# A change to a kernel

A Trainium2 kernel in raw Bass. Each change is traced through the code before it is run; then its result is given, and at the end why.

## The inputs

From the reference program:

~~~python
kernel_name = 'mk_conv_preact_d2_conv_nchw32_r2_8fecf5'
~~~

The reference program's inputs, by name, type and shape:

~~~text
x: float32 [8, 32, 192, 192]
L0_conv_w_off: float32 [64, 32, 3, 3]
L0_conv_b_off: float32 [64]
L0_conv_w_dcn: float32 [32, 32, 3, 3]
L0_conv_b_dcn: float32 [32]
L1_conv_w1: float32 [32, 64]
L1_conv_b1: float32 [64]
L1_conv_w2: float32 [64, 288]
L1_conv_b2: float32 [288]
~~~

## The kernel

This version passes the check below. Parts that the changes do not touch are left out, as marked.

~~~python
from contextlib import ExitStack
import numpy as np
import concourse.bass as bass
from concourse import mybir
F32 = mybir.dt.float32
BF16 = mybir.dt.bfloat16
U16 = mybir.dt.uint16
ALU = mybir.AluOpType
ACT = mybir.ActivationFunctionType
P = 128
C = 32
G = P // C
B, H, W = 8, 192, 192
HW = H * W
WP = W + 2
NB = 4
CHUNKS = H // (G * NB)
TOTAL = B * CHUNKS
HALF = NB // 2
N = NB * W
BLOCKS = H // G
HID = 64
EPS = 1e-5
CNT = HW // G
STILES = 8
SW = HW // G // STILES
XS, SS, YS, HS = 3, 3, 17, 4
ABOVE, MID, BELOW = 0, 1, 2
BANK = 512
Q = 2
CQ = C // Q
PAIRS = W // 2
PW = PAIRS + 2
OW = PAIRS + 1
DCN_STEP = 3
DW_STEP = 19
LAST = TOTAL - 1
TAIL = TOTAL - DW_STEP
TAPS = Q * 2 * 2 * 2
K_AVG, K_EYE, K_CEN = slice(0, P), slice(P, P + CQ), slice(P + CQ, P + CQ + TAPS)
K_SIGN = slice(P + CQ + TAPS, P + CQ + TAPS + 1)
K_ALL = P + CQ + TAPS + 1
# ... lines 43 to 50 stand in the diff
    return 3 + (n % CHUNKS in (0, CHUNKS - 1))
def s_dmas(n):
    return 2 + (n % CHUNKS % SS == 0) + 2 * (n % CHUNKS == CHUNKS - 1)
def r_dmas(n):
    return 1
def h_dmas(n):
    return 3 if n % CHUNKS == CHUNKS - 1 or n % YS == YS - 1 else 2
# ... lines 58 to 63 stand in the diff
    b, j = divmod(n, CHUNKS)
    return PADDED * b + (min(j, 2) + 1 if j < CHUNKS - 1 else PADDED)
def small_order():
    order = [("xm", 0), ("ob", 0)]
    for b in range(B + 1):
        if b:
            order += [("ym", b - 1), ("hid", b - 1), ("tap", b - 1), ("wb", b - 1)]
        if b + 1 < B:
# ... lines 72 to 78 stand in the diff
        def sem(name):
            return ctx.enter_context(nc.semaphore(name))
        xv = [sb(f"xv{s}", [P, 3, NB, WP]) for s in range(XS)]
        nb = [sb(f"nb{s}", [P, 3, NB, W]) for s in range(2)]
        du = [sb(f"du{s}", [P, NB, W]) for s in range(2)]
        dv = [sb(f"dv{s}", [P, NB, W]) for s in range(2)]
# ... lines 85 to 88 left out
        yr = sb("yr", [P, YS * NB, Q, PW])
        yh = sb("yh", [P, HS * NB, Q, PW])
        yf = sb("yf", [P, 2, Q, PW])
        ypad = [sb(f"ypad{s}", [P, Q, PW]) for s in range(2)]
        ot = [sb(f"ot{s}", [P, NB, Q, OW]) for s in range(2)]
        st = [sb(f"st{s}", [P, SW]) for s in range(2)]
# ... lines 95 to 108 left out
        w1r = sb("w1r", [P, Q, P])
        w2r = sb("w2r", [P, TAPS // 2, P])
        b2r = sb("b2r", [P, TAPS])
        b1c = sb("b1c", [P, 1])
# ... lines 113 to 115 left out
        zero = sb("zero", [P, 2 * WP])
        xs1 = sb("xs1", [P, STILES])
        xs2 = sb("xs2", [P, STILES])
        ys1 = [sb(f"ys1{s}", [P, Q, CHUNKS]) for s in range(2)]
        ys2 = [sb(f"ys2{s}", [P, CHUNKS]) for s in range(2)]
        xn = sb("xn", [P, 16])
        yn = sb("yn", [P, 16])
        half = sb("half", [P, 1])
        pv = sb("pv", [P, B])
        npiv = sb("npiv", [P, B])
        mx = [sb(f"mx{s}", [P, 1]) for s in range(2)]
        nmx = [sb(f"nmx{s}", [P, 1]) for s in range(2)]
        mvx = sb("mvx", [P, 2])
        rx = sb("rx", [P, 1])
        mvy = sb("mvy", [P, 2])
        ry = sb("ry", [P, 1])
        my_neg = sb("my_neg", [P, 1])
# ... lines 133 to 138 stand in the diff
        ob = [sb(f"ob{s}", [P, 2]) for s in range(2)]
        db = [sb(f"db{s}", [P, Q]) for s in range(2)]
        wb = sb("wb", [P, Q])
        z = ctx.enter_context(nc.psum_tensor("z", [P, 2, 2, BANK], F32))
        dc = ctx.enter_context(nc.psum_tensor("dc", [P, Q, BANK], F32))
        dw = ctx.enter_context(nc.psum_tensor("dw", [P, BANK], F32))
        sm = ctx.enter_context(nc.psum_tensor("sm", [P, BANK], F32))
# ... lines 146 to 148 left out
        cleared = sem("cleared")
        first_in = [sem(f"first_in{i}") for i in range(STILES)]
# ... lines 151 to 153 left out
        r_in = [sem(f"r_in{s}") for s in range(YS)]
        s_sh = [sem(f"s_sh{s}") for s in range(SS)]
        se_in = [sem(f"se_in{s}") for s in range(2)]
        y_sh = [sem(f"y_sh{s}") for s in range(HS)]
# ... lines 158 to 166 left out
        y_row = sem("y_row")
# ... lines 168 to 178 left out
        dcn_mm = sem("dcn_mm")
        y_done = sem("y_done")
        y_sq = sem("y_sq")
        dw_mm = sem("dw_mm")
        o_done = sem("o_done")
        small = sem("small")
        small_rd = sem("small_rd")
        x_tot = sem("x_tot")
        y_tot = sem("y_tot")
        x_step = sem("x_step")
        y_step = sem("y_step")
# ... lines 190 to 199 left out
        def wait(eng, s, value):
            if value > 0:
                eng.wait_ge(s, value)
# ... lines 203 to 206 left out
        def y_at(n):
            return n % YS * NB
# ... lines 209 to 218 left out
        def _(sp):
            def x_load(n):
                b, j = divmod(n, CHUNKS)
                k = j * NB
                wait(sp, x_free, n - XS + 1)
                v, done = xv[n % XS], x_in[n % XS]
                for view in range(3):
                    line, k0, k1 = P * k + C * (view - 1), 0, NB
                    if j == 0 and view == ABOVE:
                        sp.dma_start(v[C:P, view, 0, 1:W + 1], lines[b, 0:P - C, :]).then_inc(done, 16)
                        k0 = 1
                    if j == CHUNKS - 1 and view == BELOW:
                        sp.dma_start(v[0:P - C, view, NB - 1, 1:W + 1],
                                     lines[b, H * C - P + C:H * C, :]).then_inc(done, 16)
                        k1 = NB - 1
                    sp.dma_start(v[:, view, k0:k1, 1:W + 1],
                                 blocks_of(b, line + P * k0, k1 - k0)).then_inc(done, 16)
            def st_load(b, i):
                wait(sp, st_used, b * STILES + i - 1)
# ... lines 238 to 250 stand in the diff
                sp.wait_ge(sampled, n + 1)
                sp.wait_ge(s_pads, SS * b + min(j + 1, SS))
                wait(sp, dcn_mm, 2 * (n - 2))
                lo, hi = slice(0, P // 2), slice(P // 2, P)
                sp.dma_start(sh[lo, k:k + NB, :], sr[hi, k:k + NB, :]).then_inc(done, 16)
                if j == 0:
                    sp.dma_start(se[hi, b % 2, :], sr[lo, k, :]).then_inc(se_in[b % 2], 16)
                    sp.dma_start(fe[2 * C:3 * C, b % 2, :], sr[0:C, k, :]).then_inc(done, 16)
                    sp.dma_start(sh[hi, k:k + NB - 1, :], sr[lo, k + 1:k + NB, :]).then_inc(done, 16)
                elif k == 0:
                    sp.dma_start(sh[hi, SS * NB - 1, :], sr[lo, 0, :]).then_inc(done, 16)
                    sp.dma_start(sh[hi, 0:NB - 1, :], sr[lo, 1:NB, :]).then_inc(done, 16)
                else:
                    sp.dma_start(sh[hi, k - 1:k + NB - 1, :], sr[lo, k:k + NB, :]).then_inc(done, 16)
                if j == CHUNKS - 1:
                    sp.wait_ge(se_in[b % 2], 16 * (b // 2 + 1))
                    sp.dma_start(sh[hi, k + NB - 1, :], se[hi, b % 2, :]).then_inc(done, 16)
                    sp.dma_start(fe[C:2 * C, b % 2, :], sr[P - C:P, k + NB - 1, :]).then_inc(done, 16)
            def y_shift(n):
# ... lines 270 to 272 left out
                if j == 0:
                    sp.wait_ge(y_row, y_rows(b + 1))
                    wait(sp, e_in[b % 2], EDGES * 16 * (b // 2))
                    sp.dma_start(yf[hi, b % 2], yr[lo, k]).then_inc(f_in[b % 2], 16)
                if n != LAST:
                    wait(sp, dw_mm, Q * (n - HS + 1))
                sp.dma_start(to[lo], yr[hi, k:k + NB]).then_inc(done, 16)
                if j == CHUNKS - 1:
                    sp.wait_ge(f_in[b % 2], 16 * (b // 2 + 1))
                    sp.dma_start(to[hi, 0:NB - 1], yr[lo, k + 1:k + NB]).then_inc(done, 16)
                    sp.dma_start(to[hi, NB - 1], yf[hi, b % 2]).then_inc(done, 16)
                elif n % YS == YS - 1:
                    sp.dma_start(to[hi, 0:NB - 1], yr[lo, k + 1:k + NB]).then_inc(done, 16)
                    sp.dma_start(to[hi, NB - 1], yr[lo, 0]).then_inc(done, 16)
                else:
                    sp.dma_start(to[hi], yr[lo, k + 1:k + NB + 1]).then_inc(done, 16)
            def store(n):
                b, j = divmod(n, CHUNKS)
                sp.wait_ge(o_done, 2 * (n + 1))
                sp.dma_start(out[b, :, NB * j:NB * j + NB], ot[n % 2][:]).then_inc(o_out[n % 2], 16)
            sp.dma_start(pv[:], pivots).then_inc(pv_in, 16)
            for i in range(STILES):
                sp.dma_start(first_tile(yr, i), planes[0, i]).then_inc(first_in[i], 16)
            x_load(0)
            x_load(1)
            for i in range(TOTAL):
                b, o = divmod(i, CHUNKS)
                if 0 <= i - DW_STEP - 1:
                    store(i - DW_STEP - 1)
                for n in (i - DW_STEP + 1, i - DW_STEP + 2):
                    if 0 <= n < TOTAL and (n % CHUNKS == 0) == (n == i - DW_STEP + 1):
                        y_shift(n)
                if i:
# ... lines 306 to 323 stand in the diff
            store(TOTAL - CHUNKS - 3)
            y_shift(TOTAL - CHUNKS)
            y_shift(LAST)
            for n in range(TOTAL - CHUNKS + 1, LAST):
                y_shift(n)
                store(n - 3)
            for n in range(LAST - 3, TOTAL):
                store(n)
            for s in range(2):
                sp.wait_ge(o_out[s], 16 * TOTAL // 2)
        @block.tensor
        def _(pe):
            halves = (slice(0, 2 * C), slice(2 * C, P))
            def conv(acc, weights, whole, moved):
                for kx in range(3):
                    for m, view in zip(halves, (whole, moved)):
                        last = nc.tensor.matmul(acc[m], weights[:, kx, :], view[:, :, kx:kx + W],
                                                start=kx == 0, stop=kx == 2)
                return last
            def offsets(n, i):
                b, j = divmod(n, CHUNKS)
                v = xv[n % XS]
                if i == 0:
                    pe.wait_ge(x_in[n % XS], ring(n, XS, x_dmas))
# ... lines 348 to 350 left out
                wait(pe, z_read, 2 * (n - 1) + i + 1)
                for h in range(2):
                    k = slice(HALF * h, HALF * h + HALF)
                    last = conv(z[:, i, h, 0:HALF * W], wos[b % 2][:, i], v[:, ABOVE, k, :], v[:, BELOW, k, :])
                last.then_inc(off_mm, 1)
            def deform(n, q):
                b, j = divmod(n, CHUNKS)
                k = s_at(n)
                if q == 0:
                    if j == 0:
                        pe.wait_ge(wd_ok, b + 1)
                    pe.wait_ge(s_sh[n % SS], ring(n, SS, s_dmas))
                    if j < CHUNKS - 1:
                        pe.wait_ge(s_sh[(n + 1) % SS], ring(n + 1, SS, s_dmas))
# ... lines 365 to 367 left out
                wait(pe, y_done, Q * (n - 1) + q + 1)
                weights = wds[b % 2]
                whole, moved = sr[:, k:k + NB], sh[:, k:k + NB]
                for kx in range(3):
                    for r, view in enumerate((whole, moved)):
                        for h in range(2):
# ... lines 374 to 377 left out
                            last = nc.tensor.matmul(dc[m, q, 0:NB * PAIRS], weights[:, kx, q], view[:, :, cols],
                                                    start=first, stop=final)
                if j == CHUNKS - 1:
                    n3 = (NB - 1) * PAIRS
                    for kx in range(3):
                        for h in range(2):
                            m = slice(C * (2 + h), C * (2 + h) + C)
                            last = nc.tensor.matmul(dc[m, q, n3:n3 + PAIRS], wde[:, kx, q],
                                                    fe[:, b % 2, kx + h:kx + h + W - 1:2], start=False, stop=kx == 2)
                last.then_inc(dcn_mm, 1)
            def depthwise(n, q):
                b, j = divmod(n, CHUNKS)
                if q == 0:
                    if j == 0:
                        pe.wait_ge(wy_ok, b + 1)
                    if n == LAST:
                        pe.wait_ge(y_end, 16 * h_dmas(n))
                    else:
                        pe.wait_ge(y_sh[n % HS], ring(n, HS, h_dmas))
                    if j == CHUNKS - 1:
                        pe.wait_ge(e_in[b % 2], 16 * EDGES * (b // 2 + 1))
                if n < TAIL:
                    wait(pe, o_done, Q * n + q)
                elif n < TAIL + 2:
                    pe.wait_ge(z_read, 2 * LAST + n - TAIL + 1)
# ... lines 403 to 405 left out
                for t in range(2):
                    for m, view in zip(halves, (yr[:, k:k + NB, q], late(n)[:, :, q])):
                        last = nc.tensor.matmul(acc[m], wy[b % 2][:, q, t], view[:, :, t:t + OW],
                                                start=t == 0, stop=t == 1)
                last.then_inc(dw_mm, 1)
            def small_turn(what, b):
                wait(pe, small_rd, SMALL[what, b])
            def average(what, b, col, src):
                small_turn(what, b)
                nc.tensor.matmul(sm[:, col:col + src.shape[1]], kc[:, K_AVG], src, start=True, stop=True)\
                    .then_inc(small, 1)
            def x_mean(b):
                pe.wait_ge(x_tot, b + 1)
                average("xm", b, C_XM, xn[:, SUMS])
            def idle_products(count):
                for _ in range(count):
                    nc.tensor.matmul(z[:, 0, 0, 0:HALF * W], zero[:, 0:P], zero[:, 0:HALF * W], start=True, stop=True)
            def x_biases(b):
                pe.wait_ge(mr_ok, 2 * b + 1)
                small_turn("ob", b)
                mean = mr[b % 2][:]
                for i in range(2):
                    for m in halves:
                        nc.tensor.matmul(sm[m, C_OB + i:C_OB + i + 1], wo_sum[:, i], mean, start=True, stop=True)
                for q in range(Q):
                    for g in range(G):
                        last = nc.tensor.matmul(sm[C * g:C * g + C, C_DB + q:C_DB + q + 1], wd_sum[:, q], mean,
                                                start=True, stop=True)
                last.then_inc(small, 1)
            def y_means(b):
# ... lines 436 to 449 stand in the diff
                    last = nc.tensor.matmul(sm[:, C_TAP + t:C_TAP + TAPS:TAPS // 2], w2r[:, t, :], hid[:],
                                            start=True, stop=True)
                last.then_inc(small, 1)
            def y_bias(b):
                pe.wait_ge(wy_ok, b + 1)
                small_turn("wb", b)
                for q in range(Q):
                    for t in range(2):
                        for m in halves:
# ... lines 459 to 465 stand in the diff
            x_mean(0)
            idle_products(2)
            x_biases(0)
            for i in range(TOTAL):
                b, o = divmod(i, CHUNKS)
                c, d = i - DW_STEP, i - DCN_STEP
# ... lines 472 to 517 left out
        def _(act):
            def offset(n, i):
# ... lines 520 to 523 left out
                wait(act, sampled, n - 1)
# ... lines 525 to 537 left out
            def sides(n):
                s, v = n % 2, xv[n % XS]
                act.wait_ge(x_in[n % XS], ring(n, XS, x_dmas))
                act.wait_ge(pads, pads_set(n))
                wait(act, sampled, n - 1)
                nc.scalar.activation(nb[s][:, :, :, 1:W], v[:, :, :, 1:W], ACT.Copy)
                nc.scalar.activation(nb[s][:, :, :, 0:1], v[:, :, :, 2:3], ACT.Copy).then_inc(sided, 1)
            def mirror_row(n):
# ... lines 546 to 548 left out
                kw = dict(func=ACT.Identity, bias=half[q]) if top else dict(func=ACT.Copy)
                nc.scalar.activation(out=mv[n % 2][q, k, :], in_=zero[q, 0:W], **kw).then_inc(mirror, 1)
            def finish(n, h):
                act.wait_ge(dw_mm, 2 * n + h + 1)
                if h == 0:
                    wait(act, o_out[n % 2], 16 * (n // 2))
                nc.scalar.activation(ot[n % 2][:, :, h], dw_bank(n, h).rearrange("p (k w) -> p k w", w=OW),
                                     ACT.Identity, bias=wb[:, h:h + 1]).then_inc(o_done, 1)
            def x_sums(b, i):
                s = i % 2
                act.wait_ge(st_in[s], (b - 1) * (16 * STILES // 2) + 16 * (i // 2 + 1))
                nc.scalar.activation(st[s][:], st[s][:], ACT.Identity, bias=npiv[:, b:b + 1],
                                     accum_out=xs1[:, i:i + 1]).then_inc(centred, 1)
# ... lines 562 to 571 stand in the diff
                    .then_inc(y_sq, 1)
            def totals(first, second, to_first, to_second, signal):
                nc.scalar.activation(first, first, ACT.Identity, scale=1.0 / CNT, accum_out=to_first)
                nc.scalar.activation(second, second, ACT.Identity, scale=1.0 / CNT,
                                     accum_out=to_second).then_inc(signal, 1)
            def x_totals(b):
                act.wait_ge(st_used, (b + 1) * STILES)
                totals(xs1[:], xs2[:], xn[:, 0:1], xn[:, 1:2], x_tot)
            def y_totals(b):
                act.wait_ge(y_sq, (b + 1) * CHUNKS)
                sums = ys1[b % 2]
                nc.scalar.activation(yj[:, 0:Q], sums[:], ACT.Identity, scale=1.0 / CNT, accum_out=yn[:, 0:1])
                for q in range(Q):
                    nc.scalar.activation(yj[:, Q + q], sums[:, q], ACT.Identity, scale=Q / CNT,
                                         accum_out=ymq[:, q:q + 1])
                nc.scalar.activation(ys2[b % 2][:], ys2[b % 2][:], ACT.Identity, scale=1.0 / CNT,
                                     accum_out=yn[:, 1:2]).then_inc(y_tot, 1)
            def read(what, b, dst, src, func=ACT.Identity, **kw):
                act.wait_ge(small, SMALL[what, b] + 1)
                nc.scalar.activation(dst, src, func, **kw).then_inc(small_rd, 1)
            def hidden_read(b):
                act.wait_ge(small, SMALL["hid", b] + 1)
                for half_of, m in enumerate((slice(0, HID), slice(HID, P))):
                    last = nc.scalar.activation(hid[m, half_of:half_of + 1], sm[m, C_HID:C_HID + 1], ACT.Relu,
                                                bias=b1c[m], scale=1.0 / (2 * G))
                last.then_inc(small_rd, 1)
            def off_bias(b):
                act.wait_ge(small, SMALL["ob", b] + 1)
                nc.scalar.activation(ob[b % 2][:, 0:1], sm[:, C_OB:C_OB + 1], ACT.Identity, bias=bo[:, 0:1],
                                     scale=0.5)
                nc.scalar.activation(ob[b % 2][:, 1:2], sm[:, C_OB + 1:C_OB + 2], ACT.Identity,
                                     bias=bo[:, 1:2], scale=0.5)
                for q in range(Q):
                    last = nc.scalar.activation(db[b % 2][:, q:q + 1], sm[:, C_DB + q:C_DB + q + 1], ACT.Identity,
                                                bias=bd[:, q:q + 1])
                last.then_inc(small_rd, 1)
                act.wait_ge(small_rd, SMALL["ob", b] + 1)
            act.wait_ge(piv, 1)
            for i in range(STILES):
                act.wait_ge(first_in[i], 16)
                wait(act, st_used, i - 1)
                nc.scalar.activation(first_tile(yh, i % 2), first_tile(yr, i), ACT.Square, bias=npiv[:, 0:1],
                                     accum_out=xs2[:, i:i + 1]).then_inc(st_used, 1)
            act.wait_ge(first_sum, STILES)
            x_totals(0)
            act.wait_ge(loaded, LOADED)
            nc.scalar.activation(bo[:], bo[:], ACT.Copy, scale=0.5).then_inc(bo_half, 1)
            act.wait_ge(bo_half, 1)
            read("xm", 0, mvx[:], sm[:, C_XM:C_XM + 2])
            sides(0)
            off_bias(0)
# ... lines 623 to 628 stand in the diff
                        x_totals(b + 1)
                if b and o == 4:
                    read("ym", b - 1, mvy[:], sm[:, C_YM:C_YM + 2])
                if b and o == 5:
                    hidden_read(b - 1)
                if b and o == 6:
                    read("tap", b - 1, tapr[:], sm[:, C_TAP:C_TAP + TAPS])
                if b + 1 < B and o == 10:
                    read("xm", b + 1, mvx[:], sm[:, C_XM:C_XM + 2])
                if b and o == 0:
# ... lines 639 to 645 stand in the diff
                offset(i, 0)
                side(i, 0)
                size(i, 0)
                offset(i, 1)
                side(i, 1)
                size(i, 1)
                if c >= 0:
                    finish(c, 1)
                if e >= 0:
                    y_square(e)
                if b and o == 3:
                    y_totals(b - 1)
                if i + 1 < TOTAL:
                    sides(i + 1)
# ... lines 660 to 670 stand in the diff
            finish_both(TAIL + 3)
            read("ym", B - 1, mvy[:], sm[:, C_YM:C_YM + 2])
            finish_both(TAIL + 4)
            hidden_read(B - 1)
            finish_both(TAIL + 5)
# ... lines 676 to 682 stand in the diff
        @block.vector
        def _(dve):
            def select(n):
                b, j = divmod(n, CHUNKS)
                s, v, q = n % 2, xv[n % XS], nb[n % 2]
                at = n * LERPS
                dve.wait_ge(sided, n + 1)
                dve.wait_ge(prepped, 4 * n + 1)
                m3 = mu[s][:].bitcast(U16).unsqueeze(1).to_broadcast([P, 3, NB, W])
                nc.vector.copy_predicated(q[:, :, :, 1:W - 1], m3[:, :, :, 1:W - 1],
                                          v[:, :, :, 3:W + 1]).then_inc(lerp, 1)
                m1 = mv[s][:].bitcast(U16)
                dve.wait_ge(prepped, 4 * n + 3)
                if j in (0, CHUNKS - 1):
                    dve.wait_ge(mirror, 2 * b + 1 + (j > 0))
                dve.wait_ge(lerp, at + 1)
                nc.vector.copy_predicated(v[:, ABOVE, :, 1:W + 1], m1, v[:, BELOW, :, 1:W + 1]).then_inc(lerp, 1)
                nc.vector.copy_predicated(q[:, ABOVE], m1, q[:, BELOW]).then_inc(lerp, 1)
            def blend(n):
                s, v, q, k = n % 2, xv[n % XS], nb[n % 2], s_at(n)
                at = n * LERPS
                two, own = q[:, ABOVE:MID + 1], v[:, ABOVE:MID + 1, :, 1:W + 1]
                u2 = du[s][:].unsqueeze(1).to_broadcast([P, 2, NB, W])
                dve.wait_ge(lerp, at + 3)
                nc.vector.tensor_tensor(two, two, own, ALU.subtract).then_inc(lerp, 1)
                dve.wait_ge(lerp, at + 4)
                dve.wait_ge(prepped, 4 * n + 4)
                nc.vector.tensor_tensor(two, two, u2, ALU.mult).then_inc(lerp, 1)
                dve.wait_ge(lerp, at + 5)
                nc.vector.tensor_tensor(two, two, own, ALU.add).then_inc(x_free, 1)
                dve.wait_ge(x_free, n + 1)
                nc.vector.tensor_tensor(q[:, ABOVE], q[:, ABOVE], q[:, MID], ALU.subtract).then_inc(lerp, 1)
                dve.wait_ge(lerp, at + 6)
                nc.vector.tensor_tensor(q[:, ABOVE], q[:, ABOVE], dv[s][:], ALU.mult).then_inc(lerp, 1)
                wait(dve, dcn_mm, 2 * (n - 2))
                if n >= SS:
                    dve.wait_ge(s_sh[n % SS], ring(n - SS, SS, s_dmas))
# ... lines 720 to 739 stand in the diff
                wait(dve, first_sum, i)
                nc.vector.scalar_tensor_tensor(
                    out=st[0][:], in0=first_tile(yr, i), scalar=npiv[:, 0:1],
                    in1=zero[:, 0:1].to_broadcast([P, SW]), op0=ALU.add, op1=ALU.add,
                    accum_out=xs1[:, i:i + 1]).then_inc(first_sum, 1)
            dve.wait_ge(x_step, 2)
            top, v, m = slice(0, C), xv[0], mx[0]
            nc.vector.tensor_scalar(v[top, ABOVE, 0, 1:W + 1], zero[top, 0:W], m[top], None, ALU.add)\
                .then_inc(x_row, 1)
            dve.wait_ge(x_row, 1)
            for view in (ABOVE, BELOW):
                last = nc.vector.tensor_scalar(v[:, view, :, 0:WP:WP - 1],
                                               zero[:, 0:2 * NB].rearrange("p (k e) -> p k e", e=2), m[:], None,
                                               ALU.add)
            last.then_inc(pads, 1)
# ... lines 755 to 770 stand in the diff
            def x_norm(b):
                at = b * X_STEPS
                mean = mvx[:, 0:1]
                pool.wait_ge(small_rd, SMALL["xm", b] + 1)
                tt(mx[b % 2][:], mean, npiv[:, b:b + 1], ALU.subtract).then_inc(x_step, 1)
                tt(nmx[b % 2][:], npiv[:, b:b + 1], mean, ALU.subtract).then_inc(x_step, 1)
                tt(xn[:, M_SQ], mean, mean, ALU.mult).then_inc(x_step, 1)
                pool.wait_ge(x_step, at + 3)
                tt(xn[:, V_ALL], mvx[:, 1:2], xn[:, M_SQ], ALU.subtract).then_inc(x_step, 1)
                pool.wait_ge(x_step, at + 4)
# ... lines 781 to 787 stand in the diff
                if b >= 2:
                    pool.wait_ge(off_mm, 2 * CHUNKS * (b - 1))
                if b:
                    ts(wos[b % 2][:], wo[:], rx[:], None, ALU.mult).then_inc(wo_ok, 1)
                if b >= 2:
                    pool.wait_ge(dcn_mm, 2 * CHUNKS * (b - 1))
                ts(wds[b % 2][:], wd[:], rx[:], None, ALU.mult).then_inc(wd_ok, 1)
            def edge_weights(b):
                wait(pool, dcn_mm, Q * CHUNKS * b)
                pool.wait_ge(mr_ok, 2 * b + 2)
                ts(wde[:], wdc[:], rxs[:], None, ALU.mult).then_inc(we_ok, 1)
                pool.wait_ge(we_ok, b + 1)
            def set_pads(n):
                b, j = divmod(n, CHUNKS)
                v, m = xv[n % XS], mx[b % 2]
                wait(pool, off_mm, 2 * (n - XS + 1))
                if j in (0, CHUNKS - 1):
                    wait(pool, x_free, n - XS + 1)
                    if j > 0 and b + 1 < B:
                        pool.wait_ge(x_step, X_STEPS * (b + 2))
# ... lines 808 to 810 left out
                    ts(v[q, view, k, 1:W + 1], zero[q, 0:W], m[q], None, ALU.add).then_inc(x_row, 1)
# ... lines 812 to 815 left out
                for view in (ABOVE, BELOW):
                    last = ts(v[:, view, :, 0:WP:WP - 1],
                              zero[:, 0:2 * NB].rearrange("p (k e) -> p k e", e=2), m[:], None, ALU.add)
                last.then_inc(pads, 1)
            def set_s_pads(n):
                b = n // CHUNKS
                k = s_at(n)
                wait(pool, dcn_mm, 2 * (n - SS + 1))
                ts(sr[:, k:k + NB, 0:WP:WP - 1], zero[:, 0:2 * NB].rearrange("p (k e) -> p k e", e=2),
                   mx[b % 2][:], None, ALU.add).then_inc(s_pads, 1)
            def set_edges(b):
                if b >= 2:
                    pool.wait_ge(dcn_mm, Q * CHUNKS * (b - 1))
                pool.wait_ge(pads, pads_set(CHUNKS * b + 2))
                for at, q in enumerate((slice(0, C), slice(P - C, P))):
                    ts(fe[q, b % 2, :], zero[q, 0:WP], mx[b % 2][q], None, ALU.add).then_inc(h_pads, 1)
                    pool.wait_ge(h_pads, 2 * b + at + 1)
# ... lines 833 to 841 stand in the diff
                ts(yn[:, V_EPS], yn[:, V_ALL], EPS, None, ALU.add).then_inc(y_step, 1)
                pool.wait_ge(y_step, at + 4)
                tt(ry[:], yn[:, V_EPS], half[:], ALU.pow).then_inc(y_step, 1)
# ... lines 845 to 851 stand in the diff
                if y_at(last) < y_at(first):
                    runs = [(y_at(first), YS * NB), (0, y_at(last) + NB)]
# ... lines 854 to 862 stand in the diff
                k, to = y_at(n) + NB - 1, late(n)
                pool.wait_ge(y_row, y_rows(b + 1))
                if n == LAST:
                    pool.wait_ge(y_end, 16 * h_dmas(n))
                else:
                    pool.wait_ge(y_sh[n % HS], ring(n, HS, h_dmas))
                for p0 in (P - 3 * CQ, P - CQ):
                    pool.dma_start(yr[p0:p0 + CQ, k], ypad[b % 2][p0:p0 + CQ]).then_inc(e_in[b % 2], 16)
                for p0 in (0, C):
                    pool.dma_start(to[p0:p0 + CQ, NB - 1], ypad[b % 2][p0:p0 + CQ]).then_inc(e_in[b % 2], 16)
            def y_weights(b):
# ... lines 874 to 897 stand in the diff
            pool.wait_ge(w_sums, 2)
            tt(wo_sum[:], wo_sum[:], wo[:, :, 2], ALU.add).then_inc(w_sums, 1)
            tt(wd_sum[:], wd_sum[:], wd[:, 2], ALU.add).then_inc(w_sums, 1)
            pool.wait_ge(w_sums, 4)
            x_norm(0)
            x_weights(0)
# ... lines 904 to 909 stand in the diff
                    set_pads(i + 2)
                if o == 0:
                    set_edges(b)
# ... lines 913 to 919 stand in the diff
                    set_y_pads(b - 1)
                if b >= 2 and o == 5:
                    set_y_edges(b - 2)
                if b and o == 6:
                    y_weights(b - 1)
                if o == 6:
                    edge_weights(b)
                if b + 1 < B and o == 10:
                    x_norm(b + 1)
                if o == 10:
                    set_pads(i + 1)
                if b + 1 < B and o == 11:
# ... lines 932 to 937 stand in the diff
            y_weights(B - 1)
            set_y_edges(B - 1)
def finish_out(got):
    got = np.asarray(got).reshape(B, 2, 2, 2, CQ, BLOCKS, Q, OW)
    image = np.empty((B, CQ, Q, BLOCKS, 2, 2, PAIRS, 2), got.dtype)
    for h in range(2):
        image[..., h] = got[:, :, 1 - h, ..., h:h + PAIRS].transpose(0, 3, 5, 4, 1, 2, 6)
    return np.roll(image.reshape(B, C, H, W), 2, axis=2)
def kernel(x, L0_conv_w_off, L0_conv_b_off, L0_conv_w_dcn, L0_conv_b_dcn, L1_conv_w1, L1_conv_b1,
# ... lines 947 to 949 left out
    p = np.arange(P)
    pc = p % CQ
    pr, ph, po = p // (2 * C), p // C % 2, p // CQ % 2
    order = np.arange(C).reshape(CQ, Q).T.reshape(C)
    consts = np.zeros((P, K_ALL), np.float32)
# ... lines 955 to 957 left out
    asc = np.ascontiguousarray
# ... lines 959 to 965 left out
    w2 = np.zeros((2, HID, TAPS // 2, P), chan_w2.dtype)
    b2 = np.zeros((P, TAPS), chan_b2.dtype)
    for at, (q, t, h, o) in enumerate(np.ndindex(Q, 2, 2, 2)):
        ky, kx = 2 * pr + po - o, 2 * t + ph - h
        on = (ky >= 0) & (ky <= 2) & (kx >= 0) & (kx <= 2)
        c = Q * pc + q
        w2[q, :, at % (TAPS // 2), on] = chan_w2[:, c[on], ky[on], kx[on]].T
        b2[on, at] = chan_b2[c[on], ky[on], kx[on]]
        consts[:, P + CQ + at] = (ky == 1) & (kx == 1)
    xc = asc(np.asarray(x)[:, order])
    w_dcn = bands(asc(L0_conv_w_dcn)[order][:, order].transpose(2, 1, 3, 0))
    w_edge = np.zeros((G, C, 3, Q, 2, CQ), np.float32)
    by_row = w_dcn.reshape(G, C, 3, 2, Q, CQ)
    w_edge[2, ..., 0, :] = w_edge[3, ..., 0, :] = by_row[2, ..., 0, :, :]
    w_edge[1, ..., 1, :] = w_edge[0, ..., 1, :] = by_row[1, ..., 1, :, :]
    rows = np.roll(np.asarray(x), -1, axis=2).reshape(B, CQ, Q, CHUNKS, NB, 2, 2, PAIRS, 2)
    xr = np.zeros((B, CHUNKS, 2, 2, 2, CQ, NB, Q, PW), np.float32)
    xr[..., 1:PAIRS + 1] = rows.transpose(0, 3, 5, 8, 6, 1, 4, 2, 7)
    arrays = {
        "x": asc(xc.transpose(0, 2, 1, 3)),
        "planes": asc(xc.reshape(B, C, G, STILES, SW).transpose(0, 3, 2, 1, 4)).reshape(B, STILES, P, SW),
        "w_off": bands(asc(L0_conv_w_off).reshape(C, 2, C, 3, 3)[order][:, :, order].transpose(3, 2, 1, 4, 0)),
        "b_off": asc(np.tile(asc(L0_conv_b_off).reshape(C, 2)[order], (G, 1))),
        "w_dcn": asc(w_dcn.reshape(P, 3, 2, Q, CQ).transpose(0, 1, 3, 2, 4)).reshape(P, 3, Q, C),
        "b_dcn": asc(asc(L0_conv_b_dcn).reshape(CQ, Q)[pc]),
        "w1": asc(np.tile(asc(L1_conv_w1).reshape(CQ, Q, HID)[pc], (1, 1, 2))),
        "b1": asc(np.tile(asc(L1_conv_b1), 2)).reshape(P, 1),
        "w2": w2.reshape(P, TAPS // 2, P),
        "b2": b2,
        "consts": consts,
# ... lines 996 to 1001 stand in the diff
    args = [nc.dram_tensor(name, a.shape, mybir.dt.from_np(a.dtype), kind="ExternalInput").ap()
            for name, a in maps.items()]
    out = nc.dram_tensor("out", (B, P, BLOCKS, Q, OW), F32, kind="ExternalOutput").ap()
    block_kernel(nc, *args, out)
    got = run_bass_kernel_spmd(nc, [maps], core_ids=[0]).results[0]["out"]
    return finish_out(got)
~~~

## The check

Each version is built for the chip and then run in the instruction-level simulator with its race detector on. The run must end, and the outputs must be finite and agree with the reference within bounds. A version can fail by a data race, a semaphore race, a deadlock, NaN or inf, wrong values, a read of memory that it has not written, or a refusal by the build. The simulator fills memory that was never written with NaN and refuses most reads of bytes that still belong to an earlier tile.

## Change 1, to the kernel above

~~~diff
--- before.py
+++ after.py
@@ -43,8 +43,8 @@
 SUMS, M_REL, M_SQ, V_ALL, V_EPS = slice(0, 2), *(slice(i, i + 1) for i in range(2, 6))
 C_XM, C_OB, C_DB, C_YM, C_HID, C_TAP, C_WB = 0, 2, 4, 6, 8, 9, 9 + TAPS
 BANDS = [(g, o) for o in range(2) for g in range(G) if 0 <= g - o <= 2]
-LOADED, LOADED_LATE = 16 * 6, 16 * 4
-X_STEPS, Y_STEPS = 6, 10
+LOADED, LOADED_LATE = 16 * 6, 16 * 5
+X_STEPS, Y_STEPS = 7, 11
 LERPS = 7
 PADDED = 4
 def x_dmas(n):
@@ -58,6 +58,7 @@
 def ring(n, slots, dmas):
     return 16 * sum(dmas(m) for m in range(n % slots, n + 1, slots))
 EDGES = 4
+STAGED = -(-STILES * SW // (Q * PW))
 def y_rows(b):
     return sum(2 + (CHUNKS * m % YS > (CHUNKS * m + CHUNKS - 1) % YS) for m in range(b))
 def pads_set(n):
@@ -72,7 +73,7 @@
             order += [("xm", b + 1), ("ob", b + 1)]
     return {key: i for i, key in enumerate(order)}
 SMALL = small_order()
-def block_kernel(nc, x, planes, w_off, b_off, w_dcn, b_dcn, w1, b1, w2, b2, consts, xr, w_edge, pivots, out):
+def block_kernel(nc, x, planes, w_off, b_off, w_dcn, b_dcn, w1, b1, w2, b2, consts, xr, w_edge, pivots, w1x, out):
     with ExitStack() as ctx:
         def sb(name, shape, dt=F32):
             return ctx.enter_context(nc.sbuf_tensor(name, shape, dt))
@@ -133,6 +134,10 @@
         yj = sb("yj", [P, 2 * Q, CHUNKS])
         ymq = sb("ymq", [P, Q])
         pooled = sb("pooled", [P, Q])
+        pooled_x = sb("pooled_x", [P, 1])
+        xdev = [sb(f"xdev{s}", [P, 1]) for s in range(2)]
+        my = sb("my", [P, 1])
+        w1xr = sb("w1xr", [P, P])
         hid = sb("hid", [P, 2])
         tapr = sb("tapr", [P, TAPS])
         tap = sb("tap", [P, TAPS])
@@ -238,13 +243,6 @@
                 if b == 1 and i == 0:
                     sp.wait_ge(first_sum, STILES)
                 sp.dma_start(st[i % 2][:], planes[b, i]).then_inc(st_in[i % 2], 16)
-            def residual(n):
-                b, j = divmod(n, CHUNKS)
-                k = y_at(n)
-                wait(sp, dw_mm, Q * (n - YS + 1))
-                if n >= YS:
-                    sp.wait_ge(y_sh[(n - YS) % HS], ring(n - YS, HS, h_dmas))
-                sp.dma_start(yr[:, k:k + NB], xr[b, j]).then_inc(r_in[n % YS], 16)
             def s_shift(n):
                 b, j = divmod(n, CHUNKS)
                 k, done = s_at(n), s_sh[n % SS]
@@ -306,18 +304,13 @@
                     s_shift(i - 1)
                 if i + 2 < TOTAL:
                     x_load(i + 2)
-                if 0 <= i - DCN_STEP:
-                    residual(i - DCN_STEP)
                 if b + 1 < B and o < STILES:
                     st_load(b + 1, o)
             y_shift(TAIL + 2)
-            residual(LAST - 2)
             store(TAIL - 1)
-            residual(LAST - 1)
             y_shift(TAIL + 3)
             store(TAIL)
             s_shift(LAST)
-            residual(LAST)
             for n in range(TAIL + 4, TOTAL - CHUNKS):
                 y_shift(n)
                 store(n - 3)
@@ -436,14 +429,14 @@
                 pe.wait_ge(y_tot, b + 1)
                 average("ym", b, C_YM, yn[:, 0:2])
             def hidden(b):
-                pe.wait_ge(y_step, Y_STEPS * b + 7)
+                pe.wait_ge(y_step, Y_STEPS * b + 8)
                 if b == 0:
                     pe.wait_ge(loaded_late, LOADED_LATE)
                 small_turn("hid", b)
                 for q in range(Q):
-                    last = nc.tensor.matmul(sm[:, C_HID:C_HID + 1], w1r[:, q], pooled[:, q:q + 1],
-                                            start=q == 0, stop=q == Q - 1)
-                last.then_inc(small, 1)
+                    nc.tensor.matmul(sm[:, C_HID:C_HID + 1], w1r[:, q], pooled[:, q:q + 1], start=q == 0, stop=False)
+                nc.tensor.matmul(sm[:, C_HID:C_HID + 1], w1xr[:], pooled_x[:], start=False, stop=True)\
+                    .then_inc(small, 1)
             def taps(b):
                 small_turn("tap", b)
                 for t in range(TAPS // 2):
@@ -459,7 +452,7 @@
                             last = nc.tensor.matmul(sm[m, C_WB + q:C_WB + q + 1], wy[b % 2][:, q, t], my_neg[:],
                                                     start=t == 0, stop=t == 1)
                 last.then_inc(small, 1)
-            pe.wait_ge(cleared, 3)
+            pe.wait_ge(cleared, 5)
             pe.wait_ge(first_in[STILES - 3], 16)
             idle_products(4)
             pe.wait_ge(loaded, LOADED)
@@ -562,10 +555,22 @@
                 act.wait_ge(centred, (b - 1) * STILES + i + 1)
                 nc.scalar.activation(st[s][:], st[s][:], ACT.Square,
                                      accum_out=xs2[:, i:i + 1]).then_inc(st_used, 1)
+            def evacuate(n):
+                b, j = divmod(n, CHUNKS)
+                k = y_at(n)
+                wait(act, dw_mm, Q * (n - YS + 1))
+                if n >= YS:
+                    act.wait_ge(y_sh[(n - YS) % HS], ring(n - YS, HS, h_dmas))
+                for q in range(Q):
+                    act.wait_ge(dcn_mm, Q * n + q + 1)
+                    nc.scalar.activation(yr[:, k:k + NB, q, 1:PAIRS + 1],
+                                         dc[:, q, 0:NB * PAIRS].rearrange("p (k w) -> p k w", w=PAIRS),
+                                         ACT.Identity, bias=db[b % 2][:, q:q + 1],
+                                         accum_out=ys1[b % 2][:, q, j:j + 1]).then_inc(y_done, 1)
             def y_square(n):
                 b, j = divmod(n, CHUNKS)
                 k = y_at(n)
-                act.wait_ge(y_done, Q * (n + 1))
+                act.wait_ge(r_in[n % YS], ring(n, YS, r_dmas))
                 wait(act, y_sq, n)
                 nc.scalar.activation(junk[:].rearrange("p (k q w) -> p k q w", q=Q, w=PAIRS),
                                      yr[:, k:k + NB, :, 1:PAIRS + 1], ACT.Square, bias=nmx[b % 2][:], accum_out=ys2[b % 2][:, j:j + 1])\
@@ -623,6 +628,8 @@
             for i in range(TOTAL):
                 b, o = divmod(i, CHUNKS)
                 c, e = i - DW_STEP, i - DCN_STEP - 1
+                if e >= 0:
+                    evacuate(e)
                 if b + 1 < B and 1 < o <= STILES + 1:
                     x_sums(b + 1, o - 2)
                     if o == STILES + 1:
@@ -639,7 +646,7 @@
                     off_bias(b)
                 if b and o == 7:
                     wait(act, o_done, Q * CHUNKS * (b - 1))
-                    read("wb", b - 1, wb[:], sm[:, C_WB:C_WB + Q], bias=mvy[:, 0:1])
+                    read("wb", b - 1, wb[:], sm[:, C_WB:C_WB + Q], bias=my[:])
                     act.wait_ge(small_rd, SMALL["wb", b - 1] + 1)
                 if c >= 0:
                     finish(c, 0)
@@ -660,11 +667,15 @@
             def finish_both(n):
                 for q in range(Q):
                     finish(n, q)
+            evacuate(LAST - 3)
+            finish_both(TAIL)
             y_square(LAST - 3)
-            finish_both(TAIL)
+            evacuate(LAST - 2)
+            finish_both(TAIL + 1)
             y_square(LAST - 2)
-            finish_both(TAIL + 1)
             finish_both(TAIL + 2)
+            evacuate(LAST - 1)
+            evacuate(LAST)
             y_square(LAST - 1)
             y_square(LAST)
             y_totals(B - 1)
@@ -676,7 +687,7 @@
             read("tap", B - 1, tapr[:], sm[:, C_TAP:C_TAP + TAPS])
             finish_both(TAIL + 6)
             act.wait_ge(o_done, Q * CHUNKS * (B - 1))
-            read("wb", B - 1, wb[:], sm[:, C_WB:C_WB + Q], bias=mvy[:, 0:1])
+            read("wb", B - 1, wb[:], sm[:, C_WB:C_WB + Q], bias=my[:])
             act.wait_ge(small_rd, SMALL["wb", B - 1] + 1)
             for n in range(TOTAL - CHUNKS, TOTAL):
                 finish_both(n)
@@ -720,20 +731,7 @@
                 dve.wait_ge(lerp, at + 7)
                 nc.vector.tensor_tensor(sr[:, k:k + NB, 1:W + 1], q[:, ABOVE], q[:, MID], ALU.add)\
                     .then_inc(sampled, 1)
-            def evacuate(n):
-                b, j = divmod(n, CHUNKS)
-                k = y_at(n)
-                dve.wait_ge(r_in[n % YS], ring(n, YS, r_dmas))
-                if j == 0:
-                    dve.wait_ge(small_rd, SMALL["ob", b] + 1)
-                for q in range(Q):
-                    y = yr[:, k:k + NB, q, 1:PAIRS + 1]
-                    dve.wait_ge(dcn_mm, Q * n + q + 1)
-                    nc.vector.scalar_tensor_tensor(
-                        out=y, in0=dc[:, q, 0:NB * PAIRS].rearrange("p (k w) -> p k w", w=PAIRS),
-                        scalar=db[b % 2][:, q:q + 1], in1=y, op0=ALU.add, op1=ALU.add,
-                        accum_out=ys1[b % 2][:, q, j:j + 1]).then_inc(y_done, 1)
-            dve.wait_ge(cleared, 3)
+            dve.wait_ge(cleared, 5)
             dve.wait_ge(piv, 1)
             for i in range(STILES):
                 dve.wait_ge(first_in[i], 16)
@@ -755,16 +753,9 @@
             dve.wait_ge(loaded, LOADED)
             dve.wait_ge(x_step, X_STEPS)
             nc.vector.tensor_scalar(wos[0][:], wo[:], rx[:], None, ALU.mult).then_inc(wo_ok, 1)
-            for i in range(TOTAL - 1):
+            for i in range(TOTAL):
                 select(i)
                 blend(i)
-                if 0 <= i - DCN_STEP:
-                    evacuate(i - DCN_STEP)
-            select(LAST)
-            evacuate(LAST - 3)
-            blend(LAST)
-            for n in range(LAST - 2, TOTAL):
-                evacuate(n)
         @block.gpsimd
         def _(pool):
             ts, tt = nc.gpsimd.tensor_scalar, nc.gpsimd.tensor_tensor
@@ -781,7 +772,8 @@
                 ts(xn[:, V_EPS], xn[:, V_ALL], EPS, None, ALU.add).then_inc(x_step, 1)
                 pool.wait_ge(x_step, at + 5)
                 tt(rx[:], xn[:, V_EPS], half[:], ALU.pow).then_inc(x_step, 1)
-                pool.wait_ge(x_step, at + 6)
+                tt(xdev[b % 2][:], xn[:, 0:1], mean, ALU.subtract).then_inc(x_step, 1)
+                pool.wait_ge(x_step, at + 7)
             def x_weights(b):
                 tt(mr[b % 2][:], nmx[b % 2][:], rx[:], ALU.mult).then_inc(mr_ok, 1)
                 tt(rxs[:], kc[:, K_SIGN], rx[:], ALU.mult).then_inc(mr_ok, 1)
@@ -833,9 +825,8 @@
             def y_norm(b):
                 at = b * Y_STEPS
                 pool.wait_ge(small_rd, SMALL["ym", b] + 1)
-                tt(yn[:, M_REL], mvy[:, 0:1], nmx[b % 2][:], ALU.add).then_inc(y_step, 1)
-                pool.wait_ge(y_step, at + 1)
-                tt(yn[:, M_SQ], yn[:, M_REL], yn[:, M_REL], ALU.mult).then_inc(y_step, 1)
+                tt(my[:], mvy[:, 0:1], mx[b % 2][:], ALU.add).then_inc(y_step, 1)
+                tt(yn[:, M_SQ], mvy[:, 0:1], mvy[:, 0:1], ALU.mult).then_inc(y_step, 1)
                 pool.wait_ge(y_step, at + 2)
                 tt(yn[:, V_ALL], mvy[:, 1:2], yn[:, M_SQ], ALU.subtract).then_inc(y_step, 1)
                 pool.wait_ge(y_step, at + 3)
@@ -845,7 +836,8 @@
                 tt(pooled[:], ymq[:], mvy[:, 0:1].to_broadcast([P, Q]), ALU.subtract).then_inc(y_step, 1)
                 pool.wait_ge(y_step, at + 6)
                 ts(pooled[:], pooled[:], ry[:], None, ALU.mult).then_inc(y_step, 1)
-                ts(my_neg[:], mvy[:, 0:1], -1.0, None, ALU.mult)
+                ts(pooled_x[:], xdev[b % 2][:], ry[:], float(Q), ALU.mult, ALU.mult).then_inc(y_step, 1)
+                ts(my_neg[:], my[:], -1.0, None, ALU.mult)
             def set_y_pads(b):
                 first, last = CHUNKS * b, CHUNKS * b + CHUNKS - 1
                 runs = [(y_at(first), y_at(last) + NB)]
@@ -854,9 +846,9 @@
                 for k0, k1 in runs:
                     ts(yr[:, k0:k1, :, 0:PW:PW - 1].rearrange("p k q e -> p (k q) e"),
                        zero[:, 0:2 * Q * (k1 - k0)].rearrange("p (k e) -> p k e", e=2),
-                       mvy[:, 0:1], None, ALU.add).then_inc(y_row, 1)
+                       my[:], None, ALU.add).then_inc(y_row, 1)
                 wait(pool, e_in[b % 2], 16 * EDGES * (b // 2))
-                ts(ypad[b % 2][:].rearrange("p q w -> p (q w)"), zero[:, 0:Q * PW], mvy[:, 0:1], None,
+                ts(ypad[b % 2][:].rearrange("p q w -> p (q w)"), zero[:, 0:Q * PW], my[:], None,
                    ALU.add).then_inc(y_row, 1)
             def set_y_edges(b):
                 n = CHUNKS * b + CHUNKS - 1
@@ -874,24 +866,31 @@
                 at = b * Y_STEPS
                 pool.wait_ge(small_rd, SMALL["tap", b] + 1)
                 tt(tap[:], tapr[:], b2r[:], ALU.add).then_inc(y_step, 1)
-                pool.wait_ge(y_step, at + 8)
+                pool.wait_ge(y_step, at + 9)
                 ts(tap[:], tap[:], ry[:], None, ALU.mult).then_inc(y_step, 1)
-                pool.wait_ge(y_step, at + 9)
+                pool.wait_ge(y_step, at + 10)
                 tt(tap[:], tap[:], kc[:, K_CEN], ALU.add).then_inc(y_step, 1)
-                pool.wait_ge(y_step, at + 10)
+                pool.wait_ge(y_step, at + 11)
                 if b >= 2:
                     pool.wait_ge(dw_mm, 2 * CHUNKS * (b - 1))
                 tt(wy[b % 2][:].rearrange("p q t (s c) -> p (q t s) c", c=CQ),
                    kc[:, K_EYE].unsqueeze(1).to_broadcast([P, TAPS, CQ]),
                    tap[:].unsqueeze(2).to_broadcast([P, TAPS, CQ]), ALU.mult).then_inc(wy_ok, 1)
+            def add_residual(n):
+                b, j = divmod(n, CHUNKS)
+                k = y_at(n)
+                pool.wait_ge(y_done, Q * (n + 1))
+                pool.dma_start(yr[:, k:k + NB], xr[b, j], accum_op=ALU.add).then_inc(r_in[n % YS], 16)
             nc.gpsimd.memset(zero[:], 0.0).then_inc(cleared, 1)
             nc.gpsimd.memset(half[:], -0.5).then_inc(cleared, 1)
             nc.gpsimd.memset(hid[:], 0.0).then_inc(cleared, 1)
+            nc.gpsimd.memset(yr[:].rearrange("p k q w -> p (k q w)")[:, STILES * SW:STAGED * Q * PW], 0.0).then_inc(cleared, 1)
+            nc.gpsimd.memset(yr[:, STAGED:, :, 0:PW:PW - 1].rearrange("p k q e -> p (k q) e"), 0.0).then_inc(cleared, 1)
             for t, a in ((kc, consts), (wo, w_off), (bo, b_off), (wd, w_dcn), (bd, b_dcn), (wdc, w_edge)):
                 pool.dma_start(t[:], a).then_inc(loaded, 16)
             pool.wait_ge(pv_in, 16)
             ts(npiv[:], pv[:], -1.0, None, ALU.mult).then_inc(piv, 1)
-            pool.wait_ge(cleared, 3)
+            pool.wait_ge(cleared, 5)
             pool.wait_ge(loaded, LOADED)
             tt(wo_sum[:], wo[:, :, 0], wo[:, :, 1], ALU.add).then_inc(w_sums, 1)
             tt(wd_sum[:], wd[:, 0], wd[:, 1], ALU.add).then_inc(w_sums, 1)
@@ -904,6 +903,8 @@
             pool.wait_ge(pads, 1)
             for i in range(TOTAL):
                 b, o = divmod(i, CHUNKS)
+                if i > DCN_STEP:
+                    add_residual(i - DCN_STEP - 1)
                 if o == 0:
                     if b == 0:
                         set_pads(i + 1)
@@ -913,7 +914,7 @@
                 if o < SS:
                     set_s_pads(i)
                 if i == 0:
-                    for t, a in ((w1r, w1), (b1c, b1), (w2r, w2), (b2r, b2)):
+                    for t, a in ((w1r, w1), (w1xr, w1x), (b1c, b1), (w2r, w2), (b2r, b2)):
                         pool.dma_start(t[:], a).then_inc(loaded_late, 16)
                 if b and o == 4:
                     y_norm(b - 1)
@@ -932,6 +933,8 @@
                     set_pads(i + 1)
                     x_weights(b + 1)
                     set_pads(i + 2)
+            for n in range(LAST - DCN_STEP, TOTAL):
+                add_residual(n)
             set_y_edges(B - 2)
             y_norm(B - 1)
             set_y_pads(B - 1)
@@ -996,6 +999,7 @@
         "xr": xr.reshape(B, CHUNKS, P, NB, Q, PW),
         "w_edge": w_edge.reshape(P, 3, Q, C),
         "pivots": asc(np.tile(np.asarray(x)[:, ::Q, 0, 0].T, (P // CQ, 1))),
+        "w1x": asc(np.tile(asc(L1_conv_w1).reshape(CQ, Q, HID)[pc, po], (1, 2))),
     }
     nc = bacc.Bacc("TRN2", target_bir_lowering=False, num_devices=1)
     maps = {f"in_{name}": a for name, a in arrays.items()}
~~~

### Trace

**Step 1, the hunks.**
- Constants: LOADED_LATE 80, X_STEPS 7, Y_STEPS 11, STAGED = ceil(9216/196) = 48. The signature gains `w1x`.
- SBUF: `pooled_x`, `xdev` x2, `my`, `w1xr`; 528 B of payload per partition.
- SP: `residual` and its calls removed.
- PE: `hidden` waits for +8 and adds a third product; `cleared` becomes 5.
- ACT: gains `evacuate` (dc to yr, ys1, y_done); `y_square` waits on r_in; the wb bias becomes `my`; the tail is reordered.
- DVE: `evacuate` removed.
- Pool: xdev, my and pooled_x steps, pads from `my`, `add_residual` (accumulating DMA), two memsets, a fifth late load.
- Host: `w1x`.

**Step 2, counts.** x_norm increments: mx, nmx, M_SQ, V_ALL, V_EPS, rx, xdev = 7, and it waits at+7. y_norm: my 1, M_SQ 2, V_ALL 3, V_EPS 4, ry 5, pooled 6, scaled 7, pooled_x 8; the taps 9, 10, 11. `hidden` waits +8 and y_weights waits +9, +10, +11. Both match. There are five late loads, 80. `cleared` gets five increments. M_SQ now reads only mvy, so the dropped at+1 wait guards nothing.

**Step 3, algebra.** Is the mean still right? ys1 now sums conv plus bias. y_square sums (y - mx)^2, and the group mean of y - mx is the conv mean, because the group mean of x is mx. So V_ALL = mvy[1] - mvy[0]^2 holds, and my = mvy[0] + mx is the mean of y. Pooling: y has 8 partitions per channel and x has 4. hid scales by 1/(2G) = 1/8, and pooled_x carries Q = 2, so 4 * 2/8 = 1. In x partitions, p%32 = 16*po + pc holds channel 2*pc + po, matching `w1[pc, po]`. xdev subtracts a pivot-relative mean from a pivot-relative value. The values agree.

**Step 4, first bytes of yr.** The accumulate reads whole rows, pads included. Is any pad unwritten? The staging tiles fill 9216 flat elements (8 * 1152); the tile helper's body is left out, but STAGED is built from that product. The first memset covers 9216 to 9408 (row 47), and the second covers columns 0 and 97 of rows 48 to 67. Interiors are written by evacuate. xr is zero in its pads, and set_y_pads later overwrites any leftover finite value. Pool waits `cleared, 5` before any add. ACT waited first_in, st_used and `first_sum, STILES` before block 0 overwrites the staging area. No NaN source remains.

**Step 5, the chain for one block.** ACT waits `dcn_mm, Q*n+q+1`, writes yr and increments y_done. Pool waits `y_done, Q*(n+1)` and issues the add on r_in. ACT waits ring(n, YS, r_dmas), then squares. That r_in wait also covers the accum_out writes, since Pool's y_done wait precedes it. Block 0 gives 16, block 17 gives 32 on the same semaphore; block 17 cannot be added until ACT has passed block 0's wait. The Trainium skill puts accumulating DMA on the GpSimd queue and warns that nothing may touch its bytes meanwhile. set_y_pads(b) follows y_norm, ym, y_totals and `y_sq, 12(b+1)`, hence every r_in of the batch. Its runs cover exactly the batch's 12 slots of 17, so later blocks' adds are disjoint.

**Step 6, slot reuse.** For n = 17, ACT waits dw_mm 2 and y_sh of block 0. The edge DMAs into yr precede depthwise, which waits e_in. The read `yf <- yr[lo, k]` reports on f_in, which ACT does not wait on. Is the overwrite unordered? In y_shift(m) the y_sh transfers are issued after it on the same SP queue. The skill's DMA section says that when a later descriptor completes, an earlier one on that engine's queue has finished reading. Both copies are split over the same 64 partitions, so they use the same engines. The hazard is write-after-read only. It closes on that rule.

**Step 7, PSUM and biases.** deform(n) q waits y_done 2(n-1)+q+1, so bank q is rewritten only after ACT read it; bank 1-q is separate. db is written by ACT at o = 0 with a small_rd wait, and evacuation of that batch starts at o = 4. `my` is rewritten only after small_rd of the next ym, which follows the wb read. xdev[b%2] is read at (b+1, 4) and rewritten at (b+1, 10). xn[:, 0:1] is rewritten by x_totals(b+1) after ACT has waited on pads that Pool set after x_norm.

**Step 8, loop deadlock.** At ACT i = 4, evacuate(0) needs deform(0), issued in the PE turn of i = 3 by DCN_STEP. At i, deform(i-3) needs evacuate(i-4), at the head of ACT's turn. Pool's turn i begins with add(i-4), needing only that evacuation. ACT's y_square(i-4) at turn end needs Pool turn i-1 complete: at o = 4 that holds y_norm, which needs ACT's ym read of the same turn; at o = 5, set_y_edges needs y_sh from the SP turn of o = 4; at o = 6, the tap read; at o = 10, the xm read. Each is in ACT's own or an earlier turn. No cycle.

**Step 9, tail.** TOTAL = 96, TAIL = 77. The ACT loop ends with evacuate(91); the tail does 92, finish 77, square 92, evacuate 93, finish 78, square 93, finish 79, evacuate 94 and 95. Pool adds 92 to 95 after its loop. evacuate(94) needs depthwise(77), and evacuate(95) needs depthwise(78). s_shift(95) follows store(77), which follows finish(77), before evacuate(93). If PE issued deform(95) before depthwise(79), ACT would block at finish 79; that order stands in left-out lines. y_shift(79) is issued at the start of SP's tail, so nothing printed forces the bad order. The Pool adds precede set_y_edges(6), whose y_sh 83 needs finish 80, reached after evacuate(95) and both squares.

**Step 10, operands.** ACT reads PSUM and writes fp32 SBUF with an SBUF bias. Pool touches SBUF only, and its dual-op scalar form mixes a pointer and an immediate. The pad memset merges k and q at strides 196 and 98. w1xr is [P, P] against a [P, 128] array. The space total cannot be formed from the printed lines; growth is small.

**Step 11, weighing.** No fault is found on the printed lines. The riskiest new access is the accumulating DMA over yr rows; `pool.wait_ge(y_done, Q * (n + 1))` and ACT's r_in wait close it. The remaining doubt is PE's hidden tail order, then space. A pass is expected.

Verdict before the run: it passes the check (chance of passing: 79 in 100).

### Result

The version passed the check. It also gave the right result on a Trainium2 chip.

## Why change 1 passed

A near version failed with a data race:

~~~text
RaceCondition: Single-core race (core 0)
WRITE(yr) without proper synchronization with prior op WRITE(yr) which is Pool instruction #8, but this WRITE is only synchronized with Pool instructions through #4. The current op is SDMA packets on HWDGE queue of SP (qSPDynamicHW) engines 0,1,2,3,4,5,6,7,8,9,10,11,12,13,14,15 (#8 on engine 0).
Prior Instruction I-14153 :  PL Memset out=[dt.float32@yr_set+9212:[[13328, 128], [98, 42], [97, 2]]] mode=Const constant=0  update:S[cleared]++1
[cut]
~~~

From that version to this one:

~~~diff
--- before.py
+++ after.py
@@ -59,5 +59,5 @@
     return 16 * sum(dmas(m) for m in range(n % slots, n + 1, slots))
 EDGES = 4
-STAGED = STILES * SW // (Q * PW)
+STAGED = -(-STILES * SW // (Q * PW))
 def y_rows(b):
     return sum(2 + (CHUNKS * m % YS > (CHUNKS * m + CHUNKS - 1) % YS) for m in range(b))
@@ -453,5 +453,5 @@
                                                     start=t == 0, stop=t == 1)
                 last.then_inc(small, 1)
-            pe.wait_ge(cleared, 4)
+            pe.wait_ge(cleared, 5)
             pe.wait_ge(first_in[STILES - 3], 16)
             idle_products(4)
@@ -732,5 +732,5 @@
                 nc.vector.tensor_tensor(sr[:, k:k + NB, 1:W + 1], q[:, ABOVE], q[:, MID], ALU.add)\
                     .then_inc(sampled, 1)
-            dve.wait_ge(cleared, 4)
+            dve.wait_ge(cleared, 5)
             dve.wait_ge(piv, 1)
             for i in range(STILES):
@@ -885,4 +885,5 @@
             nc.gpsimd.memset(half[:], -0.5).then_inc(cleared, 1)
             nc.gpsimd.memset(hid[:], 0.0).then_inc(cleared, 1)
+            nc.gpsimd.memset(yr[:].rearrange("p k q w -> p (k q w)")[:, STILES * SW:STAGED * Q * PW], 0.0).then_inc(cleared, 1)
             nc.gpsimd.memset(yr[:, STAGED:, :, 0:PW:PW - 1].rearrange("p k q e -> p (k q) e"), 0.0).then_inc(cleared, 1)
             for t, a in ((kc, consts), (wo, w_off), (bo, b_off), (wd, w_dcn), (bd, b_dcn), (wdc, w_edge)):
@@ -890,5 +891,5 @@
             pool.wait_ge(pv_in, 16)
             ts(npiv[:], pv[:], -1.0, None, ALU.mult).then_inc(piv, 1)
-            pool.wait_ge(cleared, 4)
+            pool.wait_ge(cleared, 5)
             pool.wait_ge(loaded, LOADED)
             tt(wo_sum[:], wo[:, :, 0], wo[:, :, 1], ALU.add).then_inc(w_sums, 1)
~~~

The easiest place to break is the start-up of `yr`. SP loads the staging tiles with no wait for Pool's memsets, so the two must touch different bytes. The tiles fill flat elements 0 to 9215 (8 * 1152) and a row is 196 elements. With `STAGED = -(-STILES * SW // (Q * PW))`, which is 48, the strided memset starts at 9408, and the added memset covers 9216 to 9407. Both are clear of the tiles. Together they give the accumulating DMA, which reads whole rows, finite pads.

The near version floored to 47. Its memset began at 47 * 196 = 9212, inside the last tile. The message prints that memset: `yr_set+9212`, and `[98, 42]` is (68 - 47) * 2. The later write is a DMA on SP's queue, likely the load signalled by `first_in[7]`. It was ordered only through Pool instruction #4 while the memset is #8. Depending on which write lands last, a zero could replace an input element of the sums; that corruption is not run.

The rule, from the check and the message, is that two writes to the same bytes need an order. The residual path is ordered by `pool.wait_ge(y_done, Q * (n + 1))` and by ACT's wait on `r_in[n % YS]`.

The trace in hindsight. The forecast was right. Step 4 decided it, with correct ranges: 9216 to 9408 and rows 48 to 67. It asked only whether a pad stays unwritten, though, and never set the memsets against SP's unwaited loads, which is the near version's race.

Step 9 is false in "whose y_sh 83 needs finish 80": SP issues `y_shift(83)` right after `store(79)`, and its own wait is dw_mm 160, so it needs finish 79. The conclusion stands.

Step 9's doubt over PE's tail order rested on left-out lines; the result settles it, as it does the space total of step 10. Step 6 leans on the skill's queue-order rule for reads; the passing chip run does not prove that ordering.

To carry over. When memsets are added to a buffer that unwaited DMAs also fill at start-up, compare the flat start of each memset with the flat end of the DMA data, and check which way a division into rows rounds.
